# A change to a kernel

A Trainium2 kernel in raw Bass. Each change is traced through the code before it is run; then its result is given, and at the end why.

## The inputs

The reference program's inputs, by name, type and shape:

~~~text
x: float32 [50000, 128]
src: int32 [25000]
dst: int32 [25000]
edge_attr_64: float32 [25000, 64]
edge_weight: float32 [25000]
L0_gnn_W1: float32 [128, 128]
L0_gnn_b1: float32 [128]
L0_gnn_W2: float32 [128, 128]
L0_gnn_b2: float32 [128]
L1_gnn_Wqk: float32 [128, 128]
L1_gnn_bqk: float32 [128]
L1_gnn_Wv: float32 [128, 128]
L1_gnn_bv: float32 [128]
L1_gnn_Wo: float32 [128, 128]
L1_gnn_bo: float32 [128]
L1_gnn_gamma: float32 [128]
L1_gnn_beta: float32 [128]
L2_gnn_We1: float32 [320, 32]
L2_gnn_be1: float32 [32]
L2_gnn_We2: float32 [32, 128]
L2_gnn_be2: float32 [128]
L2_gnn_Wn1: float32 [256, 64]
L2_gnn_bn1: float32 [64]
L2_gnn_Wn2: float32 [64, 128]
L2_gnn_bn2: float32 [128]
L3_gnn_W: float32 [128, 128]
L3_gnn_b: float32 [128]
L3_gnn_gamma: float32 [128]
L3_gnn_beta: float32 [128]
~~~

## The kernel

This version passes the check below. Parts that the changes do not touch are left out, as marked.

~~~python
import math
from contextlib import ExitStack, contextmanager
import concourse.bass as bass
from concourse import mybir
F32 = mybir.dt.float32
BF16 = mybir.dt.bfloat16
F16 = mybir.dt.float16
I32 = mybir.dt.int32
ALU = mybir.AluOpType
ACT = mybir.ActivationFunctionType
AX_X = mybir.AxisListType.X
P = 128
D = 128
# ... lines 14 to 17 left out
NT = 200
EP = NT * P
# ... lines 20 to 23 left out
NH = 52
NTP = NH * G
# ... lines 26 to 30 left out
TW = 132
# ... lines 32 to 47 left out
def pipeline(eng, n, parts, slots=2):
# ... lines 49 to 51 left out
    def step(k):
        for part, lag, more in parts:
            if 0 <= k - lag < n + more:
                part(k - lag, (k - lag) % slots)
    for k in range(deep):
        step(k)
    with eng.Fori(0, looped - slots + 1, slots) as i:
        for k in range(deep, deep + slots):
            for part, lag, _ in parts:
                part(i + (k - lag), (k - lag) % slots)
    for k in range(deep + looped, max(n + lag + more for _, lag, more in parts)):
        step(k)
def unrolled(n, parts, slots):
    parts = [(p + (0,))[:3] for p in parts]
    for k in range(max(n + lag + more for _, lag, more in parts)):
        for part, lag, more in parts:
            if 0 <= k - lag < n + more:
                part(k - lag, (k - lag) % slots)
def bounded(eng, count, *parts):
    with eng.Fori(0, count - 1, 2) as i:
        for part in parts:
            part(i, 0)
            part(i + 1, 1)
def bounded_from(eng, first, count, *parts):
    with eng.Fori(first, count - 1, 2) as i:
        for part in parts:
            part(i, 0)
            part(i + 1, 1)
# ... lines 80 to 99 left out
def build(nc, t, debug):
    root = ExitStack()
    with root:
# ... lines 103 to 111 left out
        first_d = dram("first_d", (EP,))
        x2_d = dram("x2_d", (NN + EP, D))
        x3_d = dram("x3_d", (NN + EP, D))
        v_d = dram("v_d", (NN, TW))
# ... lines 116 to 154 left out
        urow = sb("urow", [1, 2 * TW])
        R = {n: sb("r_" + n, [P, D]) for n in ("b1", "b2", "bo", "bvo", "gamma", "beta", "bgamma", "bbeta", "b3")}
        C = {n: sb("c_" + n, [P, 1]) for n in ("be1", "be2", "bn1", "bqk", "bv")}
# ... lines 158 to 160 left out
        bank = [root.enter_context(nc.psum_tensor(f"bank{i}", [P, 512], F32)) for i in range(8)]
# ... lines 162 to 169 left out
        def load_carry(eng, g, s):
            return eng.dma_start(carry[P - 1:P, s % 4, :, :].rearrange("a j e -> a (j e)"),
                                 first_d[bass.ds(g * (G * P), G * P)].rearrange("(a e) -> a e", a=1))
# ... lines 173 to 175 left out
        def summing_parts(dve, st, tmp, root, rs, nb, link, mixed, rooted, inverted, scaled):
# ... lines 177 to 190 left out
            def weighting(columns, factor, weighted, late):
                def part(g, s):
                    at = (s + late) % rs.shape[1]
                    dve.wait_ge(inverted, g + late + 1)
                    nc.vector.tensor_tensor(rs[:, at, columns], rs[:, at, columns], factor(g, s), ALU.mult).then_inc(weighted, 1)
                return part
# ... lines 197 to 201 left out
        def rooting(act, tmp, root, mixed, rooted):
            def part(k, s):
# ... lines 204 to 206 left out
            return part
# ... lines 208 to 214 left out
        with phase() as c:
# ... lines 216 to 219 left out
            rowsF = sb("rowsF", [NT // 2, 4, 2, P], F32, c)
            wq, wv, wo, wqT, wvT = (sb(f"ld_{n}", [P, D], F32, c) for n in ("q", "v", "o", "qT", "vT"))
            tmpF, nextF = (sb(n, [P, NT], F32, c) for n in ("tmpF", "nextF"))
            tmpI = sb("tmpI", [P, NT], I32, c)
            split = {n: sb("sp_" + n, [P, NTP], F32, c) for n in ("hs", "ls", "hl", "hd", "ld")}
            cnt = sb("cnt", [P, 1], F32, c)
            before = sb("before", [NT // 2, 2], I32, c)
            beforeF = sb("beforeF", [NT // 2, 2], F32, c)
            firsts = sb("firsts", [NT // 2, 2, P], F32, c)
# ... lines 229 to 237 left out
            last_low = sb("last_low", [P, NT], F32, c)
            bc, bcd, bcs = (sb(n, [P, 2, G * P], F32, c) for n in ("bc", "bcd", "bcs"))
            ix = sb("ix", [P, 2, G], I32, c)
            er, h = (sb(n, [P, 2, G, D], F32, c) for n in ("er", "h"))
            mask, combine = (sb(n, [P, 2, G, G * P], F32, c) for n in ("mask", "combine"))
            st = sb("st", [P, 2, G, 6], F32, c)
            tmp = sb("tmp", [P, 2, 3, G], F32, c)
            neg, root, rs, nb = (sb(n, [P, 2, G], F32, c) for n in ("neg", "root", "rs", "nb"))
            in_group = sb("in_group", [P, 2, G], F32, c)
            counts = sb("counts", [P, NT], F32, c)
            sumT, sumTL = (sb(n, [P, 2, G * P], F32, c) for n in ("sumT", "sumTL"))
            edgesT = sb("edgesT", [P, 2, 64], F32, c)
            edge_cols = sb("edge_cols", [P, 2, P], F32, c)
            across = sb("across", [P, D + 2], F32, c)
            reach = sb("reach", [P, 2, G * P], F32, c)
            he = sb("he", [P, 2, G, D], F32, c)
            binv = sb("binv", [P, 2, G], F32, c)
            add = sb("add", [P, 2, G, D], F32, c)
            junk = sb("junk", [P, G * P], F32, c)
            later = sb("later", [P, 3, G], F32, c)
            to = sb("to", [P, 2, G], I32, c)
            to_all = sb("to_all", [P, NT], I32, c)
            dump = sb("dump", [P, G], F32, c)
            ms = sb("ms", [P, 2, G, 8], F32, c)
            dinv = sb("dinv", [P, NT], F32, c)
            last_cols = sb("last_cols", [P, 2 * G], F32, c)
            weight = [W["W1"], W["W2"]]
            loads, zeroed, zero_ready, vec, columns_ps, columns_in, weights_ps, act_link, rows_out, x_copied, \
                hot_ready, lows_ready, hot_used, deg_ready, root_ready, totals_ready, offsets_ps, meta_ready, meta_out, \
                groups_ready, cols_ready, cols_ps, set_up, firsts_ready = (sem(n) for n in (
                    "loads", "zeroed", "zero_ready", "vec", "columns_ps", "columns_in", "weights_ps", "act_link", "rows_out",
                    "x_copied", "hot_ready", "lows_ready", "hot_used", "deg_ready", "root_ready", "totals_ready", "offsets_ps",
                    "meta_ready", "meta_out", "groups_ready", "cols_ready", "cols_ps", "set_up", "firsts_ready"))
            ms_in = [sem(f"ms_in{s}") for s in range(2)]
            q = [{n: sem(f"c{conv}_{n}") for n in (
                "ix_ready", "stats_link", "mixed", "rooted", "inverted", "scaled", "row_link", "h_ready", "mask_ready",
                "sums_ps", "sums_in", "across_ps", "across_in", "reach_ready", "he_ps", "count_link", "binv_ready", "he_ready",
                "combine_ready", "comb_ps", "later_link", "to_ready", "add_ready", "added", "landed", "last_cols_ready",
                "last_ps", "last_in")} for conv in range(2)]
            er_in, bc_in, sums_out, sums_back, bcd_in, bcs_in = (
# ... lines 278 to 283 stand in the diff
                    enumerate(("src", "dst", "next_dst"))]
            plan += [(before[:, 1:2], as_col(t["dst"][(NT // 2) * P - 1:EP - 1:P])),
                     (before[1:NT // 2, 0:1], as_col(t["dst"][P - 1:(NT // 2) * P - 1:P])),
                     (before[0:1, 0:1], as_col(t["next_dst"][EP - 1:EP]))]
            plan += [(K[:, :], t["consts"][:, 0:K_COLS]), (K0[:, :], t["consts"][:, K_COLS:K_COLS + Z_COLS])]
            plan += [(rowsF[:, 3, :, :], t["edge_weight"].rearrange("(a r p) -> r a p", a=2, p=P))]
            plan += [(wq[:, :], t["L1_gnn_Wqk"]), (wv[:, :], t["L1_gnn_Wv"]), (wo[:, :], t["L1_gnn_Wo"]),
                     (W["W1"][:, :], t["L0_gnn_W1"]), (W["W2"][:, :], t["L0_gnn_W2"]), (W["W3"][:, :], t["L3_gnn_W"]),
                     (W["We1a"][:, 0:32], t["L2_gnn_We1"][0:D, :]), (W["We1b"][:, 0:32], t["L2_gnn_We1"][D:2 * D, :]),
                     (W["We1c"][0:64, 0:32], t["L2_gnn_We1"][2 * D:2 * D + 64, :]), (W["We2"][0:32, :], t["L2_gnn_We2"]),
                     (W["Wn1a"][:, 0:64], t["L2_gnn_Wn1"][0:D, :]), (W["Wn1b"][:, 0:64], t["L2_gnn_Wn1"][D:2 * D, :]),
                     (W["Wn2"][0:64, :], t["L2_gnn_Wn2"]),
                     (W["Wn2"][64:65, :], t["L2_gnn_bn2"].rearrange("(a n) -> a n", a=1)),
                     (C["be1"][0:32, :], as_col(t["L2_gnn_be1"])), (C["be2"][:, :], as_col(t["L2_gnn_be2"])),
                     (C["bn1"][0:64, :], as_col(t["L2_gnn_bn1"])), (C["bqk"][:, :], as_col(t["L1_gnn_bqk"])),
                     (C["bv"][:, :], as_col(t["L1_gnn_bv"])),
                     (wb[0:1, :], t["L3_gnn_b"].rearrange("(a n) -> a n", a=1)),
                     (wb[1:2, :], t["consts"][0:1, K_ROW1:K_ROW1 + P])]
            plan += [(R[dst][:, :], t[n].partition_broadcast(P)) for dst, n in
                     (("b1", "L0_gnn_b1"), ("b2", "L0_gnn_b2"), ("bo", "L1_gnn_bo"), ("gamma", "L1_gnn_gamma"),
                      ("beta", "L1_gnn_beta"), ("bgamma", "L3_gnn_gamma"), ("bbeta", "L3_gnn_beta"), ("b3", "L3_gnn_b"))]
            with nc.Block() as block:
                @block.sync
                def _(sp):
                    for dst, src in plan:
                        sp.dma_start(dst, src, allow_slow_non_contiguous=True).then_inc(loads, 16)
# ... lines 310 to 323 stand in the diff
                            sp.wait_ge(e["mask_ready"], g + 1)
                            sp.dma_start(bc[:, s, :], dst_d[bass.ds(g * (G * P), G * P)].partition_broadcast(P)).then_inc(
                                bc_in[conv][s], 16)
                        def store_sums(g, s):
                            sp.wait_ge(e["sums_in"], g + 3)
# ... lines 329 to 334 stand in the diff
                                sp.dma_start(sum1_d[k * P * 28:(k + 1) * P * 28, :].rearrange("(p r) f -> p (r f)", p=P),
                                              zero_rows[:, 0:28 * D]).then_inc(zeroed, 16)
                            sp.dma_start(sum1_d[NN:NN + G * P, :].rearrange("(p r) f -> p (r f)", p=P), zero_rows[:, 0:G * D]).then_inc(
                                zeroed, 16)
                            sp.wait_ge(meta_ready, 1)
                            sp.dma_start(meta_d.rearrange("(p l) m -> p (l m)", p=NHI),
                                         meta[:, :, :].rearrange("p l m -> p (l m)")).then_inc(meta_out, 16)
                        for s in range(2):
                            hold("sp", sp, sums_out[conv][s], n * 8 + 16)
                        def load_back(g, s):
                            sp.wait_ge(e["he_ps"], g + 1)
                            sp.dma_start(sumTL[:, s, :], sum_d[bass.ds(g * P, P), :]).then_inc(sums_back[conv][s], 16)
                            sp.wait_ge(e["reach_ready"], g + 1)
                            sp.dma_start(bcd[:, s, :], dst_d[bass.ds(g * (G * P), G * P)].partition_broadcast(P)).then_inc(
                                bcd_in[conv][s], 16)
                            sp.wait_ge(e["combine_ready"], g + 1)
                            sp.dma_start(bcs[:, s, :], src_d[bass.ds(g * (G * P), G * P)].partition_broadcast(P)).then_inc(
                                bcs_in[conv][s], 16)
                        bounded(sp, n, load_back)
                    stages(0)
                    stages(1)
# ... lines 356 to 361 stand in the diff
                    nc.gpsimd.memset(eps[:, :], EPS).then_inc(zero_ready, 1)
                    nc.gpsimd.memset(combine[:, :, :, :], 0.0).then_inc(zero_ready, 1)
                    nc.gpsimd.memset(high_rows[:, :, :], 1.0).then_inc(zero_ready, 1)
                    nc.gpsimd.memset(carry[:, :, :, :], 0.0).then_inc(zero_ready, 1)
                    pool.wait_ge(groups_ready, 1)
                    n = groups_of_low(pool)
                    def stages(conv):
                        e = q[conv]
                        def gathers(g, s):
                            pool.wait_ge(e["h_ready"], g + 1)
                            nc.gpsimd.tensor_copy(ix[:, s, :], srcI[:, bass.ds(g * G, G)]).then_inc(e["ix_ready"], 1)
                            hold("pool", pool, e["ix_ready"], g + 1)
                            for j in range(G):
                                gather(pool, er[:, s, j, :], t["x"] if conv == 0 else sum1_d, ix[:, s, j:j + 1], er_in[conv][s])
                                if conv == 1:
                                    gather(pool, ms[:, s, j, :], meta_d, ix[:, s, j:j + 1], ms_in[s])
                        if conv == 1:
                            pool.wait_ge(meta_out, 16)
                        bounded(pool, n, gathers)
                        if conv == 0:
                            pool.wait_ge(zeroed, 16 * (NN // (P * 28) + 1))
                        else:
                            pool.wait_ge(x_copied, 16 * (NX // COPY))
                        def scatter(g, s):
                            if conv == 1:
                                nc.gpsimd.tensor_copy(to[:, s, :], to_all[:, bass.ds(g * G, G)]).then_inc(e["to_ready"], 1)
                            hold("pool", pool, e["to_ready"], g + 1)
                            hold("pool", pool, e["add_ready"], g + 3)
                            for j in range(G):
                                pool.indirect_dma_start(out=sum1_d if conv == 0 else x1_d,
                                                        out_offset=bass.IndirectOffsetOnAxis(ap=to[:, s, j:j + 1], axis=0),
                                                        in_=add[:, s, j, :], in_offset=None,
                                                        compute_op=ALU.add).then_inc(e["added"], 16)
                            pool.wait_ge(e["added"], g * (16 * G) + 16 * G)
                            pool.sem_inc(e["landed"], 1)
                        pool.sem_inc(e["landed"], 2)
                        bounded(pool, n, scatter)
                    stages(0)
                    stages(1)
                @block.tensor
                def _(pe):
                    pe.wait_ge(loads, 16 * len(plan))
                    nc.tensor.transpose(bank[4][:, 0:D], wq[:, :], ident)
                    nc.tensor.transpose(bank[4][:, D:2 * D], wv[:, :], ident).then_inc(weights_ps, 1)
# ... lines 406 to 419 stand in the diff
                    pe.wait_ge(cols_ready, 1)
                    nc.tensor.matmul(bank[4][:, 0:1], ones, cnt[:, :], start=True, stop=True)
                    nc.tensor.matmul(bank[4][:, 1:2], edge_cols[:, 0, :], ones[:, 0:1], start=True, stop=True).then_inc(cols_ps, 1)
                    pe.wait_ge(groups_ready, 1)
                    n = groups_of_low(pe)
                    pe.sem_inc(hot_used, 2)
                    pe.wait_ge(set_up, 1)
                    def histogram(g, s, of_low=False):
                        pe.wait_ge(hot_ready, g + 1)
                        pe.wait_ge(lows_ready, g + 1)
                        for j in range(G):
                            nc.tensor.matmul(bank[0][0:NHI, :], hot[:, s, j, 0:NHI], lows[:, s, 0, j, :], start=False, stop=False,
                                             skip_group_check=True)
                            if of_low:
                                nc.tensor.matmul(bank[1][0:NHI, :], hot[:, s, j, 2 * NHI:], lows[:, s, 0, j, :], start=False,
                                                 stop=False, skip_group_check=True)
                            last = nc.tensor.matmul(bank[2][0:NHI, :], hot[:, s, j, NHI:2 * NHI], lows[:, s, 1, j, :], start=False,
                                                    stop=False, skip_group_check=True)
                        last.then_inc(hot_used, 1)
                    def stages(conv):
                        e = q[conv]
                        pe.sem_inc(e["sums_ps"], 2)
                        pe.sem_inc(e["he_ps"], 2)
                        pe.sem_inc(e["comb_ps"], 2)
                        def sums(g, s):
                            if conv == 0:
                                histogram(g, s, True)
                            pe.wait_ge(e["h_ready"], g + 3)
                            pe.wait_ge(e["mask_ready"], g + 3)
                            pe.wait_ge(e["sums_in"], g + 1)
                            for k in range(G):
                                last = nc.tensor.matmul(group_sums[s][:, :], h[:, s, k, :], mask[:, s, k, :], start=k == 0,
                                                        stop=k == G - 1)
                            last.then_inc(e["sums_ps"], 1)
                        bounded(pe, n, sums)
                        if conv == 0:
                            bounded_from(pe, n, NH, histogram)
                            pe.wait_ge(totals_ready, 1)
                            nc.tensor.matmul(bank[5][0:NHI, 0:1], K0[0:NHI, Z_AFTER:Z_AFTER + NHI], totals[:, :], start=True,
                                             stop=True).then_inc(offsets_ps, 1)
                        pe.wait_ge(e["sums_in"], n + 2)
                        if conv == 0:
                            pe.wait_ge(cols_ready, 2)
                            nc.tensor.matmul(side[:, D:D + 1], edge_cols[:, 1, :], ones[:, 0:1], start=True, stop=True)
                        nc.tensor.matmul(side[:, 0:D], edgesT[:, :, :].rearrange("p b r -> p (b r)"), weight[conv][:, :], start=True,
                                         stop=True).then_inc(e["across_ps"], 1)
                        pe.wait_ge(e["across_in"], 1)
                        def hyperedges(g, s):
                            pe.wait_ge(e["reach_ready"], g + 3)
                            hold("pe", pe, sums_back[conv][s], pre_count(g, s, 1))
                            pe.wait_ge(e["he_ready"], g + 1)
                            for j in range(G):
                                at, tile = (j % 2) * TW, slice(j * P, (j + 1) * P)
                                nc.tensor.matmul(he_bank[j // 2][:, at:at + D + 1], reach[:, s, tile], across[:, 0:D + 1], start=True,
                                                 stop=False)
                                last = nc.tensor.matmul(he_bank[j // 2][:, at:at + D], sumTL[:, s, tile], weight[conv][:, :],
                                                        start=False, stop=True)
                            last.then_inc(e["he_ps"], 1)
                        def combined(g, s):
                            pe.wait_ge(e["he_ready"], g + 2)
                            pe.wait_ge(e["combine_ready"], g + 3)
                            pe.wait_ge(e["add_ready"], g + 1)
                            for j in range(G):
                                for k in range(j + 1):
                                    last = nc.tensor.matmul(comb_bank[s][:, j * P:(j + 1) * P], combine[:, s, k, j * P:(j + 1) * P],
                                                            he[:, s, k, :], start=k == 0, stop=k == j)
                            last.then_inc(e["comb_ps"], 1)
                        lagged(pe, n, hyperedges, combined)
                        pe.wait_ge(e["last_cols_ready"], 1)
                        for s in range(2):
                            for k in range(G):
                                last = nc.tensor.matmul(side[:, 256:256 + D],
                                                        last_cols[:, s * G + k:s * G + k + 1].to_broadcast([P, P]), he[:, s, k, :],
                                                        start=s + k == 0, stop=s + k == G)
                        last.then_inc(e["last_ps"], 1)
                    stages(0)
                    stages(1)
                @block.scalar
                def _(act):
                    act.preload_act_table(ACT.Sqrt)
                    act.wait_ge(weights_ps, 1)
                    nc.scalar.activation(wqT[:, :], bank[4][:, 0:D], ACT.Copy)
                    nc.scalar.activation(wvT[:, :], bank[4][:, D:2 * D], ACT.Copy).then_inc(act_link, 1)
# ... lines 503 to 509 stand in the diff
                    n = groups_of_low(act)
                    act.wait_ge(set_up, 1)
                    def signs(g, s):
                        hold("act", act, hot_used, g + 1)
                        for j in range(G):
                            last = nc.scalar.activation(lows[:, s, 0, j, :], iota[:, :], ACT.Sign,
                                                        bias=split["ls"][:, bass.ds(g * G + j, 1)])
                        last.then_inc(lows_ready, 1)
                    def stages(conv):
                        e = q[conv]
                        act.sem_inc(e["h_ready"], 2)
                        act.sem_inc(e["sums_in"], 2)
                        act.sem_inc(e["he_ready"], 1)
                        act.sem_inc(e["add_ready"], 2)
                        def relus(g, s):
                            if conv == 0:
                                signs(g, s)
                                act.wait_ge(e["mixed"], g + 1)
                                nc.scalar.activation(root[:, s, :], tmp[:, s, 2, :], ACT.Sqrt, bias=eps[:, :],
                                                     scale=1.0 / D).then_inc(e["rooted"], 1)
                            act.wait_ge(e["scaled"], g + 1)
                            act.wait_ge(e["sums_ps"], g + 1)
                            if conv == 0:
                                for j in range(G):
                                    last = nc.scalar.activation(h[:, s, j, :], er[:, s, j, :], ACT.Relu, bias=nb[:, s, j:j + 1],
                                                                scale=rs[:, s, j:j + 1])
                            else:
                                last = nc.scalar.activation(h[:, s, :, :], er[:, s, :, :], ACT.Relu)
                            last.then_inc(e["h_ready"], 1)
                        def sums(g, s):
                            act.wait_ge(e["sums_ps"], g + 3)
                            hold("act", act, sums_out[conv][s], (g - s) * 8 + 16)
                            nc.scalar.activation(edgesT[:, 0, bass.ds(g, 1)], group_sums[s][:, 0:1], ACT.Copy)
                            nc.scalar.activation(edgesT[:, 1, bass.ds(g, 1)], group_sums[s][:, G * P - 1:G * P], ACT.Copy)
                            nc.scalar.activation(sumT[:, s, :], group_sums[s][:, :], ACT.Copy).then_inc(e["sums_in"], 1)
                        lagged(act, n, relus, sums)
                        if conv == 0:
                            for k in range(NX // COPY):
                                act.dma_start(x1_d[k * COPY:(k + 1) * COPY, :].rearrange("(p r) f -> p (r f)", p=P),
                                              t["x"][k * COPY:(k + 1) * COPY, :].rearrange("(p r) f -> p (r f)", p=P)).then_inc(x_copied, 16)
                            bounded_from(act, n, NH, signs)
                            act.wait_ge(deg_ready, 1)
                            nc.scalar.activation(a["root"][:, :], a["w"][:, :], ACT.Sqrt).then_inc(root_ready, 1)
                        def rows_of_edges(g, s):
                            act.wait_ge(e["binv_ready"], g + 1)
                            act.wait_ge(e["comb_ps"], g + 1)
                            for j in range(G):
                                last = nc.scalar.activation(he[:, s, j, :], he_bank[j // 2][:, (j % 2) * TW:(j % 2) * TW + D], ACT.Copy,
                                                            scale=binv[:, s, j:j + 1])
                            last.then_inc(e["he_ready"], 1)
                        def additions(g, s):
                            act.wait_ge(e["comb_ps"], g + 3)
                            hold("act", act, e["landed"], g + 1)
                            if conv == 0:
                                last = nc.scalar.activation(add[:, s, :, :], comb_bank[s][:, :].rearrange("p (j f) -> p j f", j=G),
                                                            ACT.Copy)
                            else:
                                for j in range(G):
                                    last = nc.scalar.activation(add[:, s, j, :], comb_bank[s][:, j * P:(j + 1) * P], ACT.Copy,
                                                                scale=dinv[:, bass.ds(g * G + j, 1)])
                            last.then_inc(e["add_ready"], 1)
                        lagged(act, n, rows_of_edges, additions)
                    stages(0)
                    stages(1)
                @block.vector
                def _(dve):
                    count = [0]
                    def link(ins):
# ... lines 578 to 591 stand in the diff
                    link(nc.vector.tensor_copy(srcI[:, :], srcF[:, :]))
                    link(nc.vector.tensor_copy(dstI[:, :], dstF[:, 1:NT + 1]))
                    dve.wait_ge(cols_ps, 1)
                    link(nc.vector.tensor_copy(across[:, D + 1:D + 2], bank[4][:, 1:2]))
                    link(nc.vector.tensor_scalar(cnt[:, :], bank[4][:, 0:1], float(LOW_STEP + 1), float(LOW_STEP - 1), ALU.max, ALU.add))
                    link(nc.vector.tensor_copy(low_groups[:, :], cnt[:, :]))
                    link(nc.vector.tensor_single_scalar(low_groups[:, :], low_groups[:, :], 10, ALU.arith_shift_right))
                    link(nc.vector.tensor_copy(cnt[:, :], low_groups[:, :]))
                    link(nc.vector.tensor_scalar(cnt[:, :], cnt[:, :], 2.0, None, ALU.mult))
# ... lines 601 to 614 stand in the diff
                        link(nc.vector.tensor_single_scalar(tmpI[:, :], whole[:, :], NLO - 1, ALU.bitwise_and))
                        link(nc.vector.tensor_copy(split[lo][:, 0:NT], tmpI[:, :]))
                    link(nc.vector.tensor_scalar(split["ls"][:, 0:NT], split["ls"][:, 0:NT], -1.0, 0.5, ALU.mult, ALU.add))
                    link(nc.vector.tensor_scalar(split["hl"][:, 0:NT], split["hs"][:, 0:NT], 1.0, None, ALU.add))
                    link(nc.vector.tensor_tensor(split["hl"][:, 0:NT], split["hl"][:, 0:NT], low[:, :], ALU.mult))
                    link(nc.vector.tensor_scalar(split["hl"][:, 0:NT], split["hl"][:, 0:NT], -1.0, None, ALU.add))
                    dve.sem_inc(set_up, 1)
                    link(nc.vector.tensor_tensor(seg_end[:, :], dstF[:, 1:NT + 1], nextF[:, :], ALU.not_equal))
                    link(nc.vector.tensor_scalar(last_low[:, :], dstF[:, 1:NT + 1], float(HEDGES - 1), None, ALU.is_equal))
                    link(nc.vector.tensor_tensor(last_low[:, :], last_low[:, :], seg_end[:, :], ALU.mult))
                    link(nc.vector.tensor_scalar(tmpF[:, :], edge_no, float(NN), None, ALU.add))
                    link(nc.vector.tensor_tensor(nextF[:, :], dstF[:, 1:NT + 1], tmpF[:, :], ALU.subtract))
                    link(nc.vector.tensor_tensor(nextF[:, :], nextF[:, :], seg_end[:, :], ALU.mult))
                    link(nc.vector.tensor_tensor(nextF[:, :], nextF[:, :], tmpF[:, :], ALU.add))
                    link(nc.vector.tensor_copy(out_row[:, :], nextF[:, :]))
                    link(nc.vector.tensor_copy(dump[:, :], tmpF[:, 0:G]))
                    link(nc.vector.tensor_scalar(tmpF[:, :], dstF[:, 1:NT + 1], float(N), None, ALU.is_lt))
                    link(nc.vector.tensor_tensor(seg_end[:, :], seg_end[:, :], tmpF[:, :], ALU.mult))
                    link(nc.vector.tensor_copy(beforeF[:, :], before[:, :]))
                    for k in range(2):
                        link(nc.vector.tensor_scalar(firsts[:, k, :], rowsF[:, 1, k, :], beforeF[:, k:k + 1], None, ALU.is_equal))
                    dve.sem_inc(firsts_ready, 1)
                    dve.wait_ge(act_link, 2)
                    link(nc.vector.tensor_tensor(R["bvo"][:, :], bank[7][:, D:2 * D], R["bo"][:, :], ALU.add))
                    def histogram(g, s, of_low=False):
                        dve.wait_ge(hot_used, g + 1)
                        for j in range(G):
                            at = bass.ds(g * G + j, 1)
                            for k, hi in enumerate(("hs", "hd", "hl") if of_low else ("hs", "hd")):
                                nc.vector.tensor_scalar(hot[:, s, j, k * NHI:(k + 1) * NHI], iota[:, 0:NHI], split[hi][:, at], None,
                                                        ALU.is_equal)
                            last = nc.vector.tensor_scalar(lows[:, s, 1, j, :], iota[:, :], split["ld"][:, at], None, ALU.is_equal)
                        last.then_inc(hot_ready, 1)
                    def finalize():
                        node = a["node"] = a["x"]
                        dve.wait_ge(hot_used, NH + 2)
                        for k, name in ((0, "s"), (1, "h")):
                            link(nc.vector.tensor_copy(a["z"][:, 1:NLO + 1], bank[k][0:NHI, :]))
                            link(nc.vector.tensor_scalar(a["z"][:, 0:1], a["z"][:, NLO:NLO + 1], -1.0, None, ALU.mult))
                            link(nc.vector.tensor_tensor(deg[name][:, :], a["z"][:, 1:NLO + 1], a["z"][:, 0:NLO], ALU.subtract))
# ... lines 655 to 703 left out
                    def stages(conv):
# ... lines 705 to 742 left out
                        def masks(g, s):
# ... lines 744 to 761 left out
                            if conv == 0:
                                dve.wait_ge(e["mask_ready"], g + 3)
                                nc.vector.tensor_copy(counts[:, bass.ds(g * G, G)], in_group[:, s, :])
                                scales(g, s)
                        bounded(dve, n, masks)
                        if conv == 0:
                            bounded_from(dve, n, NH, histogram)
                            link(nc.vector.tensor_scalar(edge_cols[:, 1, 0:NGE], counts[:, 0:NT:G], first_row, None, ALU.mult))
                            link(nc.vector.tensor_scalar(edge_cols[:, 1, 64:64 + NGE], counts[:, G - 1:NT:G], last_row, None, ALU.mult))
# ... lines 771 to 776 left out
                        def reached(g, s):
# ... lines 778 to 807 left out
                            for b in range(2):
                                last = nc.vector.tensor_tensor(
                                    binv[:, s, 2 * b:2 * b + 2], he_bank[b][:, D:D + TW + 1:TW],
                                    counts[:, bass.ds(g * G + 2 * b, 2)], ALU.add)
# ... lines 812 to 826 left out
        S = 4
        def slot_count(g, s, dmas):
            return (g - s) * (16 // S * dmas) + 16 * dmas
        with phase() as c:
# ... lines 831 to 845 left out
            with nc.Block() as block:
# ... lines 847 to 886 left out
                def _(act):
                    act.preload_act_table(ACT.Sqrt)
                    act.wait_ge(set_up, 1)
                    def of(g, s):
                        hold("act", act, row_ready, g + 1)
                        nc.scalar.activation(of_group[:, s, :], last_bias[:, :], ACT.Copy,
                                             scale=pick[:, bass.ds(g, 1)]).then_inc(of_ready, 1)
                    def tails(g, s):
                        act.wait_ge(rows_in[s], (g - s) * 4 + 32)
                        nc.scalar.activation(T[:, s, :, D:HW], mt[:, s, :, :], ACT.Copy).then_inc(tail_ready, 1)
# ... lines 897 to 916 left out
        with phase() as c:
# ... lines 918 to 933 left out
            sums = sb("sums", [P, 4, G, TW], F32, c)
# ... lines 935 to 953 left out
            with nc.Block() as block:
# ... lines 955 to 996 left out
                def _(dve):
# ... lines 998 to 1012 left out
                    def scores(g, s):
                        dve.wait_ge(r_ps, g + 1)
                        for j in range(G):
                            last = nc.vector.scalar_tensor_tensor(
                                out=junk[:, j, :], in0=rp[j // 2][:, (j % 2) * TW:(j % 2) * TW + D + 1], scalar=float(D) ** -0.5,
# ... lines 1018 to 1080 left out
                def _(act):
                    act.preload_act_table(ACT.Sqrt)
                    act.wait_ge(set_up, 1)
                    def weigh(g, s):
                        act.wait_ge(e_ready, g + 1)
                        for j in range(G):
                            last = nc.scalar.activation(xs[:, s, j, 0:D + 1], xs[:, s, j, 0:D + 1], ACT.Copy,
                                                        scale=e[:, s, j:j + 1])
                        last.then_inc(weighted, 1)
                    def hdT_copy(g, s):
                        act.wait_ge(hdT_ps, g + 1)
                        nc.scalar.activation(hdT[:, s % 2, :], hdT_p[:, :], ACT.Copy).then_inc(hdT_in, 1)
                    def total(j):
                        def part(g, s):
                            act.wait_ge(sum_ps, g * G + j + 1)
                            nc.scalar.activation(sums[:, s % 4, j, 0:D + 1], sum_p[:, 0:D + 1], ACT.Copy).then_inc(sum_in, 1)
                        return part
                    def attT_copy(g, s):
                        act.wait_ge(attT_ps, g + 1)
                        nc.scalar.activation(attT[:, s % 2, :], attT_p[:, :], ACT.Copy).then_inc(attT_in, 1)
# ... lines 1101 to 1109 left out
                    def nodes_normed(half):
                        def part(g, s):
# ... lines 1112 to 1116 left out
                        return part
# ... lines 1118 to 1121 left out
                def _(pe):
# ... lines 1123 to 1128 left out
                    def product(g, s):
                        pe.wait_ge(score_ready, g + 1)
                        pe.wait_ge(hdT_in, g + 1)
                        for j in range(G):
                            out = rp[j // 2][:, (j % 2) * TW:(j % 2) * TW + D + 1]
                            nc.tensor.matmul(out, hdT[:, s % 2, j * P:(j + 1) * P], Wscore[:, :], start=True, stop=False)
                            last = nc.tensor.matmul(out, ones[0:1, :], urow[:, 0:D + 1], start=False, stop=True)
                        last.then_inc(r_ps, 1)
                    def total(j):
                        def part(g, s):
# ... lines 1139 to 1147 left out
                        return part
# ... lines 1149 to 1162 left out
        with phase() as c:
# ... lines 1164 to 1183 left out
            nv = sb("nv", [P, 4, B, TW], F32, c)
# ... lines 1185 to 1206 left out
            with nc.Block() as block:
# ... lines 1208 to 1221 left out
                def _(sp):
# ... lines 1223 to 1247 left out
                    def store_v(g, s):
                        sp.wait_ge(nv_ready, g + 5)
                        sp.dma_start(chunk_of(r_d, g, D, TW), nv[:, s % 4, :, :]).then_inc(nv_stored[s % 4], 16)
                        sp.dma_start(chunk_of(v_d, g, 0, TW), nv[:, s % 4, :, :]).then_inc(nv_stored[s % 4], 16)
# ... lines 1252 to 1258 left out
                def _(dve):
                    nc.vector.memset(nhid[64:65, :, :], 1.0)
                    nc.vector.memset(nv[:, :, :, D + 2:TW], 0.0)
# ... lines 1262 to 1337 left out
                def _(act):
# ... lines 1339 to 1347 left out
                    def hsT_copy(g, s):
                        act.wait_ge(hT_ps, g + 1)
                        nc.scalar.activation(hsT[:, s % 2, :], hs_p[:, :], ACT.Copy).then_inc(hsT_in, 1)
                    def hidden(g, s):
                        act.wait_ge(hid_ps, g + 1)
                        nc.scalar.activation(hid[:, s % 2, :], hid_p[0:32, :], ACT.Relu, bias=C["be1"][0:32, :]).then_inc(hid_in, 1)
                    def message(g, s):
                        act.wait_ge(msg_ps, g + 1)
                        nc.scalar.activation(msg[:, s % 2, :], msg_p[:, :], ACT.Relu, bias=C["be2"][:, :]).then_inc(msg_in, 1)
                    def nhidden(g, s):
                        act.wait_ge(nhid_ps, g + 1)
                        nc.scalar.activation(nhid[0:64, s % 2, :], nhid_p[0:64, :], ACT.Relu, bias=C["bn1"][0:64, :]).then_inc(nhid_in, 1)
# ... lines 1360 to 1363 left out
                    def total(j):
                        def part(g, s):
                            act.wait_ge(sum_ps, g * G + j + 1)
                            nc.scalar.activation(sums[:, s % 4, j, :], sum_p[:, 0:D], ACT.Copy).then_inc(sum_in, 1)
                        return part
# ... lines 1369 to 1388 left out
                def _(pe):
# ... lines 1390 to 1418 left out
                    def total(j):
                        def part(g, s):
# ... lines 1421 to 1428 left out
                        return part
                    pipeline(pe, NGE, [(total(0), 6), (nhidden, 5), (total(1), 6), (hidden, 4), (total(2), 6),
                                       (nmessage, 5), (message, 4), (total(3), 6), (transposes, 3)], S8)
        with phase() as c:
            S8 = 8
            xs = sb("xs", [P, S8, G, TW], F32, c)
            rd = sb("rd", [P, S8, G, RW], F32, c)
            B = 2 * G
            nv = sb("nv", [P, 4, B, TW], F32, c)
# ... lines 1438 to 1444 left out
            sums = sb("sums", [P, 4, G, TW], F32, c)
# ... lines 1446 to 1458 left out
            with nc.Block() as block:
# ... lines 1460 to 1497 left out
                def _(dve):
                    nc.vector.memset(bank[7][:, :], 0.0)
                    nc.vector.memset(xs[:, :, :, D:TW], 1.0)
# ... lines 1501 to 1544 left out
                def _(act):
                    act.preload_act_table(ACT.Sqrt)
                    act.wait_ge(set_up, 1)
                    def total(j):
                        def part(g, s):
                            act.wait_ge(sum_ps, g * G + j + 1)
                            nc.scalar.activation(sums[:, s % 4, j, 0:D + 1], sum_p[:, 0:D + 1], ACT.Copy).then_inc(sum_in, 1)
                        return part
# ... lines 1553 to 1564 left out
                def _(pe):
# ... lines 1566 to 1570 left out
                    def total(j):
                        def part(g, s):
# ... lines 1573 to 1581 left out
                        return part
                    def moments(j):
                        def part(g, s):
# ... lines 1585 to 1592 left out
                        return part
                    def node_moments(j):
                        def part(g, s):
# ... lines 1596 to 1602 left out
                        return part
# ... lines 1604 to 1656 left out
        with phase() as c:
# ... lines 1658 to 1665 left out
            with nc.Block() as block:
# ... lines 1667 to 1690 left out
                def _(act):
                    act.preload_act_table(ACT.Copy)
                    def to_sbuf(g, s):
                        act.wait_ge(wT_ps, g + 1)
                        nc.scalar.activation(wT[:, s, :], bank[s % 2][:, :], ACT.Copy).then_inc(wT_in, 1)
# ... lines 1696 to 1702 left out
                def _(dve):
                    dve.sem_inc(y_used, 2)
                    def part(g, s):
# ... lines 1706 to 1717 left out
                    pipeline(dve, NGN, [(part, 0)], S8)
# ... lines 1719 to 1742 left out
def kernel(**inputs):
# ... lines 1744 to 1755 left out
    arrays["dst"] = padded(inputs["dst"], EP, N)
    arrays["next_dst"] = padded(arrays["dst"][1:], EP, N + 1)
# ... lines 1758 to 1765 left out
~~~

## The check

Each version is built for the chip and then run in the instruction-level simulator with its race detector on. The run must end, and the outputs must be finite and agree with the reference within bounds. A version can fail by a data race, a semaphore race, a deadlock, NaN or inf, wrong values, a read of memory that it has not written, or a refusal by the build. The simulator fills memory that was never written with NaN and refuses most reads of bytes that still belong to an earlier tile.

## Change 1, to the kernel above

~~~diff
--- before.py
+++ after.py
@@ -278,6 +278,7 @@
                 [[sem(f"c{conv}_{n}{s}") for s in range(2)] for conv in range(2)]
                 for n in ("er_in", "bc_in", "sums_out", "sums_back", "bcd_in", "bcs_in"))
             group_sums, he_bank, comb_bank, side = [bank[3], bank[4]], [bank[3], bank[4]], [bank[5], bank[6]], bank[7]
+            columns = [bank[3][:, 0:NT], bank[3][:, 256:256 + NT], bank[6][:, 0:NT], bank[6][:, 256:256 + NT]]
             def as_col(ap):
                 return ap.rearrange("(n a) -> n a", a=1)
             plan = [(rows[:, k, :, :], t[n].rearrange("(a r p) -> r a p", a=2, p=P)) for k, n in
@@ -310,14 +311,12 @@
                     sp.wait_ge(columns_in, 1)
                     for k, table in ((0, src_d), (1, dst_d)):
                         sp.dma_start(table.rearrange("(a r p) -> r a p", a=2, p=P), rowsF[:, k, :, :]).then_inc(rows_out, 16)
-                    sp.wait_ge(firsts_ready, 1)
-                    sp.dma_start(first_d.rearrange("(a r p) -> r a p", a=2, p=P), firsts[:, :, :]).then_inc(rows_out, 16)
                     sp.wait_ge(groups_ready, 1)
                     n = groups_of_low(sp)
                     for s in range(2):
                         for conv in range(2):
                             sp.sem_inc(sums_out[conv][s], 16)
-                    sp.wait_ge(rows_out, 48)
+                    sp.wait_ge(rows_out, 32)
                     def stages(conv):
                         e = q[conv]
                         def load_bc(g, s):
@@ -329,6 +328,8 @@
                             sp.dma_start(sum_d[bass.ds(g * P, P), :], sumT[:, s, :]).then_inc(sums_out[conv][s], 16)
                         lagged_by_two(sp, n, load_bc, store_sums)
                         if conv == 0:
+                            sp.wait_ge(firsts_ready, 1)
+                            sp.dma_start(first_d.rearrange("(a r p) -> r a p", a=2, p=P), firsts[:, :, :]).then_inc(rows_out, 16)
                             zero_rows = combine[:, :, :, :].rearrange("p s k e -> p (s k e)")
                             sp.wait_ge(zero_ready, 2)
                             for k in range(NN // (P * 28)):
@@ -356,6 +357,7 @@
                     sp.wait_ge(zeroed, 16 * (NN // (P * 28) + 1))
                     sp.wait_ge(x_copied, 16 * (NX // COPY))
                     sp.wait_ge(meta_out, 16)
+                    sp.wait_ge(rows_out, 48)
                 @block.gpsimd
                 def _(pool):
                     nc.gpsimd.memset(base[:, :], math.e)
@@ -406,14 +408,14 @@
                     pe.wait_ge(columns_in, 1)
                     for k in range(4):
                         for b in range(2):
-                            last = nc.tensor.transpose(bank[k][:, b * (NT // 2):(b + 1) * (NT // 2)], rowsF[:, k, b, :],
+                            last = nc.tensor.transpose(columns[k][:, b * (NT // 2):(b + 1) * (NT // 2)], rowsF[:, k, b, :],
                                                        K[0:NT // 2, K_ID:K_ID + NT // 2])
                     last.then_inc(columns_ps, 1)
                     pe.wait_ge(act_link, 1)
                     nc.tensor.matmul(bank[5][:, 0:D], wqT[:, :], wqT[:, :], start=True, stop=True)
                     nc.tensor.matmul(bank[5][:, D:D + 1], wqT[:, :], C["bqk"][:, :], start=True, stop=True)
-                    nc.tensor.matmul(bank[6][0:1, 0:D], C["bqk"][:, :], wqT[:, :], start=True, stop=True)
-                    nc.tensor.matmul(bank[6][0:1, D:D + 1], C["bqk"][:, :], C["bqk"][:, :], start=True, stop=True)
+                    nc.tensor.matmul(bank[5][0:1, 256:256 + D], C["bqk"][:, :], wqT[:, :], start=True, stop=True)
+                    nc.tensor.matmul(bank[5][0:1, 256 + D:256 + D + 1], C["bqk"][:, :], C["bqk"][:, :], start=True, stop=True)
                     nc.tensor.matmul(bank[7][:, 0:D], wvT[:, :], wo[:, :], start=True, stop=True)
                     nc.tensor.matmul(bank[7][:, D:2 * D], C["bv"][:, :].to_broadcast([P, P]), wo[:, :], start=True,
                                      stop=True).then_inc(weights_ps, 1)
@@ -503,7 +505,7 @@
                     act.wait_ge(weights_ps, 2)
                     nc.scalar.activation(Wscore[:, :], bank[5][:, 0:D + 1], ACT.Copy)
                     for j in range(2):
-                        nc.scalar.activation(urow[:, j * TW:j * TW + D + 1], bank[6][0:1, 0:D + 1], ACT.Copy)
+                        nc.scalar.activation(urow[:, j * TW:j * TW + D + 1], bank[5][0:1, 256:256 + D + 1], ACT.Copy)
                     nc.scalar.activation(W["Wvo"][:, :], bank[7][:, 0:D], ACT.Copy).then_inc(act_link, 1)
                     act.wait_ge(zero_ready, 2)
                     act.wait_ge(groups_ready, 1)
@@ -578,14 +580,20 @@
                         count[0] += 1
                         ins.then_inc(vec, 1)
                         dve.wait_ge(vec, count[0])
+                    for k in range(3):
+                        nc.vector.memset(bank[k][:, :], 0.0)
+                    for part in split.values():
+                        nc.vector.memset(part[:, NT:NTP], -1.0)
+                    nc.vector.memset(edgesT[:, :, :], 0.0)
+                    nc.vector.memset(counts[:, :], 0.0)
+                    link(nc.vector.memset(edge_cols[:, :, :], 0.0))
                     dve.wait_ge(loads, 16 * len(plan))
                     nc.vector.tensor_copy(rowsF[:, 0:3, :, :], rows[:, :, :, :]).then_inc(columns_in, 1)
                     dve.wait_ge(columns_ps, 1)
                     for k, dst in enumerate((srcF[:, :], dstF[:, 1:NT + 1], nextF[:, :], ew[:, :])):
-                        link(nc.vector.tensor_copy(dst, bank[k][:, 0:NT]))
+                        link(nc.vector.tensor_copy(dst, columns[k]))
                     link(nc.vector.tensor_scalar(low[:, :], dstF[:, 1:NT + 1], float(HEDGES), None, ALU.is_lt))
                     link(nc.vector.tensor_reduce(cnt[:, :], low[:, :], AX_X, ALU.add))
-                    link(nc.vector.memset(edge_cols[:, :, :], 0.0))
                     link(nc.vector.tensor_scalar(edge_cols[:, 0, 0:NGE], dstF[:, 1:NT + 1:G], first_row, None, ALU.mult))
                     nc.vector.tensor_scalar(edge_cols[:, 0, 64:64 + NGE], dstF[:, G:NT + 1:G], last_row, None, ALU.mult).then_inc(
                         cols_ready, 1)
@@ -601,14 +609,8 @@
                     link(nc.vector.tensor_copy(low_groups[:, :], cnt[:, :]))
                     dve.sem_inc(groups_ready, 1)
                     n = groups_of_low(dve)
-                    for k in range(3):
-                        link(nc.vector.memset(bank[k][:, :], 0.0))
                     link(nc.vector.memset(dstF[:, 0:1], -1.0))
-                    link(nc.vector.memset(edgesT[:, :, :], 0.0))
-                    link(nc.vector.memset(counts[:, :], 0.0))
                     link(nc.vector.tensor_copy(iota[:, :], K0[:, Z_IOTA:Z_IOTA + NLO]))
-                    for part in split.values():
-                        link(nc.vector.memset(part[:, NT:NTP], -1.0))
                     for whole, hi, lo in ((srcI, "hs", "ls"), (dstI, "hd", "ld")):
                         link(nc.vector.tensor_single_scalar(tmpI[:, :], whole[:, :], LO_BITS, ALU.arith_shift_right))
                         link(nc.vector.tensor_copy(split[hi][:, 0:NT], tmpI[:, :]))
~~~

### Trace

1. The hunks in order.
- H1: new list `columns`: `bank[3][:, 0:200]`, `bank[3][:, 256:456]`, `bank[6][:, 0:200]`, `bank[6][:, 256:456]`.
- H2: SP drops the `firsts_ready` wait and the `first_d` store here; the `rows_out` wait goes 48 to 32.
- H3: that wait and store return in `stages(0)`, after `lagged_by_two`.
- H4: `sp.wait_ge(rows_out, 48)` at the end of the SP block.
- H5: the eight PE transposes write `columns[k]` (banks 3, 6) instead of banks 0 to 3; the two `urow` matmuls move from `bank[6]` to `bank[5][0:1, 256:385]`.
- H6: ACT reads `urow` from `bank[5][0:1, 256:385]`.
- H7: DVE memsets of banks 0 to 2, the `split` tails, `edgesT`, `counts`, `edge_cols` move to the top, only the last linked; the column copies read `columns[k]`.
- H8: the old linked memsets are removed.

2. Shapes of `columns`. With `NT // 2` = 100, k=0 writes bank 3 columns 0:100 and 100:200, k=1 bank 3 columns 256:356 and 356:456, k=2 and k=3 the same ranges of bank 6. The highest column is 455, inside the 512 fp32 columns of a bank. Input `rowsF[:, k, b, :]` is [100, 128], output [128, 100] fp32, written by PE to PSUM. The ranges are disjoint. None of the eight accumulates onto another, and the Trainium skill, PSUM — Partial Sum Buffer, states that `first_mm` clears written-bits and leaves data, so earlier columns survive later transposes into the bank.

3. Are banks 3 and 6 read only after all writes, and rewritten only after the reads? DVE passes `dve.wait_ge(columns_ps, 1)`, incremented by the last transpose; matmuls complete in program order on PE, so all eight have landed. The four copies are linked. While they run, PE writes banks 5 and 7 and ACT reads banks 4, 5, 7; with the `urow` matmuls moved, PE no longer writes bank 6 in that window. The next PE writes to bank 3 (`group_sums[0]`) and bank 6 (`comb_bank[1]`) come after `pe.wait_ge(cols_ready, 1)`, which DVE increments on an instruction issued after the linked copies. Ordered by `cols_ready`.

4. `bank[5]` with four matmuls. Columns 0:128 and 128 on 128 partitions, then 256:384 and 384 on partition 0. Each has `start=True, stop=True`, so each overwrites its own columns and nothing depends on bits cleared by a neighbour. ACT reads after `act.wait_ge(weights_ps, 2)`; the second increment sits on the last `bank[7]` matmul, behind all four. The read `256:256 + D + 1` is columns 256 to 384, exactly those written. The next PE write to bank 5 is the `offsets_ps` matmul, after `bounded(pe, n, sums)`, whose trip 0 waits `h_ready >= 3`; ACT presets 2 and adds the third from an activation issued after the `Wscore` and `urow` copies. The order of these reads against that write is as it was for `Wscore`, and the ScalarE queue is strict FIFO.

5. Written-bits of banks 0 to 2. The histogram matmuls use `start=False`. Before, transposes wrote those banks and the memset followed; now no PE instruction writes them ahead of the histogram in the printed lines. The memset puts 0.0 in all 512 columns; with a bit set the matmul adds onto zero, with a bit clear it overwrites, and both give the same sum. This is the trn2 idiom of zero seed without `first_mm`. The first matmul write sets the bits, so trips 1 to 51 accumulate.

6. Are the unlinked memsets ordered? Seventeen lines shrink to: three bank memsets, five `split` memsets, `edgesT`, `counts` with no increment, then `link(memset(edge_cols))`. Their targets are disjoint, so no hazard exists among them. The link increments `vec` to 1 on completion of the last and DVE waits for it. The Trainium skill, PSUM — Partial Sum Buffer, gives the VectorE queue as strict FIFO and states that an engine-attached increment fires on completion. The kernel's own signals (`last.then_inc(hot_ready, 1)`) rest on the same reading: one increment on the last instruction of a run. Consumers:
- banks 0 to 2: PE waits `set_up >= 1`, incremented by DVE after many further links.
- `split[...][:, 200:NTP]`: histogram trip g=50 reads columns 200 to 203 if G=4 (the definition of G is left out; `G * P` fills a 512-column bank); ACT `signs` waits `set_up`, DVE reads after the link.
- `edgesT`: ACT writes after `act.wait_ge(set_up, 1)`.
- `counts`, `edge_cols`: later DVE writes follow the `vec` wait.
All sit behind the link.

7. Does anything touch those bytes before the memsets' new position? At the start PE writes only `bank[4]`, after `loads`. The DMA `plan` targets none of `split`, `edgesT`, `counts`, `edge_cols`. This is the first printed `phase()`; lines 208 to 214 are left out. The waits that vanish with H8 are only each link's own `vec` wait; `count[0]` is counted at build time, so the numbers stay consistent. `edge_cols[:, 0, ...]` writes still follow their memset.

8. `rows_out`. Two DMAs (`src_d`, `dst_d`) give 16 + 16 = 32. `sp.wait_ge(rows_out, 32)` runs when only those two are issued; the third is issued by SP itself later in program order, so 32 can be met only by both tables landing. `load_bc` and `load_back` read `dst_d` and `src_d` behind it. The third store brings 48, and H4 waits for 48, the total. No wait lies on a value between that different increments could meet.

9. Can the moved `firsts_ready` wait block? DVE increments it in straight setup code, before `dve.wait_ge(act_link, 2)` and before its `stages`. SP's loop ahead of the wait needs `mask_ready` from DVE's `masks`, which DVE reaches only after that increment. So the wait is already met when SP arrives. DVE setup waits on `loads`, `columns_ps`, `cols_ps`, none of which needs the store. No cycle forms.

10. Source and destination of the late store. `firsts` is written by two linked `tensor_scalar` instructions before `firsts_ready`; no later writer of `firsts` appears in the printed lines, and H4 keeps it alive until the DMA has landed. `first_d` is read by `load_carry`; no call to it appears in the printed SP, POOL or ACT code of this phase. Its callers in later phases are in lines left out. The store is complete before SP leaves the block through H4. The `if conv == 0` guard makes it run once.

11. Weighing. No printed line shows an unordered access, a bank shared by two engines at once, an ambiguous wait or a cycle. The riskiest new accesses are the ten unlinked memsets, closed by `link(nc.vector.memset(edge_cols[:, :, :], 0.0))` and `set_up`, and the DVE reads of bank 6, closed by moving the `urow` matmuls to bank 5 and by `pe.wait_ge(cols_ready, 1)`. If a failure came, a data race on those memsets is the likeliest form. The forecast is a pass.

Verdict before the run: it passes the check (chance of passing: 85 in 100).

### Result

The version passed the check. It also gave the right result on a Trainium2 chip.

## Why change 1 passed

A near version failed with a data race:

~~~text
PsumBankConflict: PSUM bank conflict (core 0): DVE READ(bank6) and the earlier PE WRITE(bank6) both use PSUM bank 6, partitions 0-31, and nothing orders them: the earlier instruction is PE instruction #14 and engine DVE is only synchronized with PE instructions through #10.
Prior Instruction I-668 :  PE Matmult out=[dt.float32@bank6_set+128:[[512, 1], [1, 1]]] in=[dt.float32@c_bqk_0_set:[[1, 128], [1, 1]], dt.float32@c_bqk_0_set:[[1, 128], [1, 1]]] start_tensor_calc=True stop_tensor_calc=True tile_size=(128, 32) tile_position=(0, 0) 
[cut]
~~~

From that version to this one:

~~~diff
--- before.py
+++ after.py
@@ -279,5 +279,5 @@
                 for n in ("er_in", "bc_in", "sums_out", "sums_back", "bcd_in", "bcs_in"))
             group_sums, he_bank, comb_bank, side = [bank[3], bank[4]], [bank[3], bank[4]], [bank[5], bank[6]], bank[7]
-            columns = [bank[3][:, 0:NT], bank[3][:, 256:256 + NT], bank[6][:, 256:256 + NT], bank[7][:, 256:256 + NT]]
+            columns = [bank[3][:, 0:NT], bank[3][:, 256:256 + NT], bank[6][:, 0:NT], bank[6][:, 256:256 + NT]]
             def as_col(ap):
                 return ap.rearrange("(n a) -> n a", a=1)
@@ -415,6 +415,6 @@
                     nc.tensor.matmul(bank[5][:, 0:D], wqT[:, :], wqT[:, :], start=True, stop=True)
                     nc.tensor.matmul(bank[5][:, D:D + 1], wqT[:, :], C["bqk"][:, :], start=True, stop=True)
-                    nc.tensor.matmul(bank[6][0:1, 0:D], C["bqk"][:, :], wqT[:, :], start=True, stop=True)
-                    nc.tensor.matmul(bank[6][0:1, D:D + 1], C["bqk"][:, :], C["bqk"][:, :], start=True, stop=True)
+                    nc.tensor.matmul(bank[5][0:1, 256:256 + D], C["bqk"][:, :], wqT[:, :], start=True, stop=True)
+                    nc.tensor.matmul(bank[5][0:1, 256 + D:256 + D + 1], C["bqk"][:, :], C["bqk"][:, :], start=True, stop=True)
                     nc.tensor.matmul(bank[7][:, 0:D], wvT[:, :], wo[:, :], start=True, stop=True)
                     nc.tensor.matmul(bank[7][:, D:2 * D], C["bv"][:, :].to_broadcast([P, P]), wo[:, :], start=True,
@@ -506,5 +506,5 @@
                     nc.scalar.activation(Wscore[:, :], bank[5][:, 0:D + 1], ACT.Copy)
                     for j in range(2):
-                        nc.scalar.activation(urow[:, j * TW:j * TW + D + 1], bank[6][0:1, 0:D + 1], ACT.Copy)
+                        nc.scalar.activation(urow[:, j * TW:j * TW + D + 1], bank[5][0:1, 256:256 + D + 1], ACT.Copy)
                     nc.scalar.activation(W["Wvo"][:, :], bank[7][:, 0:D], ACT.Copy).then_inc(act_link, 1)
                     act.wait_ge(zero_ready, 2)
~~~

The change moves the column transposes out of banks 0 to 2, so DVE now reads `columns[k]` from banks 3 and 6 after only `dve.wait_ge(columns_ps, 1)`. That wait covers the eight transposes, not the six weight matmuls PE issues next. The deciding rule comes from the Trainium skill, PSUM — Partial Sum Buffer: two engines on one bank and quadrant at once collide, even on disjoint columns.

The near version put `columns[2]` at `bank[6][:, 256:256 + NT]` and left the `urow` matmuls on `bank[6][0:1, 0:D]` and `bank[6][0:1, D:D + 1]`. The message names the second, I-668, a PE write to bank 6, partitions 0-31, as PE instruction #14, with DVE synchronized only through #10 (two weight transposes plus eight column transposes). The message is cut before the DVE instruction, but the copy of `columns[2]` is the only DVE read of bank 6 between `dve.wait_ge(columns_ps, 1)` and `dve.wait_ge(cols_ps, 1)`. In the original kernel those matmuls were safe because DVE copied from banks 0 to 3. The near version's `columns[3]` in `bank[7]` meets the `wvT` and `bv` matmuls the same way (not run separately); the passing version does not have this.

Here the `urow` matmuls write `bank[5][0:1, 256:256 + D]` and the next column, and ACT reads them after `act.wait_ge(weights_ps, 2)`. PE leaves banks 3 and 6 alone until after `pe.wait_ge(cols_ready, 1)`.

The trace in hindsight. Step 3 decided it: it listed the banks PE and ACT use while DVE copies the columns and found banks 3 and 6 free.

Step 6 is false in one count: "Seventeen lines shrink to". The change removes eleven linked memsets (3 banks, 5 `split` tails, `edgesT`, `counts`, `edge_cols`) and reissues eleven, ten unlinked and one linked.

Step 6 took G = 4 from a left-out definition, step 7 rested on left-out lines for the start of the phase, and step 10 on the unseen callers of `load_carry`. The pass settles, for the checker, that the ten unlinked memsets are ordered before their consumers and that the late `first_d` store races nothing.

To carry over. When PSUM data moves to another bank, list every instruction of another engine that touches that bank and quadrant, except those that the reader's wait covers and those behind that engine's own wait for a signal that shows the read complete. Disjoint columns do not separate them.
